# Expert weight prefetch ordering and the lifetime of the expert output staging buffers in a fused layernorm, MoE and attention kernel

A Trainium2 kernel in raw Bass, reviewed for correctness before it was run.

## The reference

~~~python
import numpy as np
import jax
import jax.numpy as jnp
def _softmax(x, axis=-1):
    return jax.nn.softmax(x, axis=axis)
def _gelu(x):
    return jax.nn.gelu(x, approximate=True)
def _silu(x):
    return jax.nn.silu(x)
def _sigmoid(x):
    return jax.nn.sigmoid(x)
def _layernorm(x, axis=-1, eps=1e-05):
    m = jnp.mean(x, axis=axis, keepdims=True)
    v = jnp.var(x, axis=axis, keepdims=True)
    return (x - m) / jnp.sqrt(v + eps)
def _scatter_add(tgt, idx, src, axis=0):
    return tgt.at[idx].add(src)
def _segment_sum(src, seg, n):
    return jax.ops.segment_sum(src, seg, n)
kernel_name = 'mk_prb_d1_jaxref_r4_fb2474'
def setup_inputs(seed: int=0):
    np.random.seed(seed)
    _w = jnp.asarray
    def _L0_attn_setup():
        import jax, jax.numpy as jnp
        import numpy as np
        B, S, E = (2, 512, 256)
        H, D = (16, 64)
        def _attention(q, k, v):
            dtype = q.dtype
            logits = jnp.einsum('bqhd,bkhd->bhqk', q.astype(jnp.float32), k.astype(jnp.float32))
            logits = logits / jnp.sqrt(jnp.float32(q.shape[-1]))
            mask = jnp.tril(jnp.ones((q.shape[1], q.shape[1]), dtype=jnp.bool_))
            neg = jnp.asarray(-0.7 * jnp.finfo(logits.dtype).max, dtype=logits.dtype)
            logits = jnp.where(mask, logits, neg)
            probs = jax.nn.softmax(logits, axis=-1).astype(dtype)
            return jnp.einsum('bhqk,bkhd->bqhd', probs, v)
        key = jax.random.key(seed)
        k1, k2, k3 = jax.random.split(key, 3)
        x = jax.random.normal(k1, (B, S, E), dtype=jnp.float32)
        w_qkv = jax.random.normal(k2, (E, H, 3 * D), dtype=jnp.float32) * 0.01
        w_out = jax.random.normal(k3, (H, D, E), dtype=jnp.float32) * 0.01
        return {'x': x, 'w_qkv': w_qkv, 'w_out': w_out}
    _L0_attn_in = _L0_attn_setup()
    def _L0_ffn_setup():
        import jax, jax.numpy as jnp
        import numpy as np
        E = 8
        K = 2
        CAP_FACTOR = 1.0
        key = jax.random.key(seed)
        k0, k1, k2, k3 = jax.random.split(key, 4)
        B, S, M, H = (4, 512, 256, 1024)
        x = jax.random.normal(k0, (B, S, M), jnp.float32)
        wg = jax.random.normal(k1, (M, E), jnp.float32) * 0.02
        w1 = jax.random.normal(k2, (E, M, H), jnp.float32) * 0.02
        b1 = jnp.zeros((E, H), jnp.float32)
        w2 = jax.random.normal(k3, (E, H, M), jnp.float32) * 0.02
        b2 = jnp.zeros((E, M), jnp.float32)
        return {'x': x, 'wg': wg, 'w1': w1, 'b1': b1, 'w2': w2, 'b2': b2}
    _L0_ffn_in = _L0_ffn_setup()
    _d = {'L0_attn_x': _L0_attn_in['x'], 'L0_attn_w_qkv': _L0_attn_in['w_qkv'], 'L0_attn_w_out': _L0_attn_in['w_out'], 'L0_ffn_wg': _L0_ffn_in['wg'], 'L0_ffn_w1': _L0_ffn_in['w1'], 'L0_ffn_b1': _L0_ffn_in['b1'], 'L0_ffn_w2': _L0_ffn_in['w2'], 'L0_ffn_b2': _L0_ffn_in['b2']}
    _x0 = _d['L0_attn_x']
    _d['L0_attn_x'] = jax.random.normal(jax.random.fold_in(jax.random.key(seed), 1), (8, 1024, 256), dtype=_x0.dtype)
    del _x0
    return _d
def reference(L0_attn_x, L0_attn_w_qkv, L0_attn_w_out, L0_ffn_wg, L0_ffn_w1, L0_ffn_b1, L0_ffn_w2, L0_ffn_b2):
    def _L0_attn_ref(x, w_qkv, w_out):
        import jax, jax.numpy as jnp
        import numpy as np
        B, S, E = (2, 512, 256)
        H, D = (16, 64)
        def _attention(q, k, v):
            dtype = q.dtype
            logits = jnp.einsum('bqhd,bkhd->bhqk', q.astype(jnp.float32), k.astype(jnp.float32))
            logits = logits / jnp.sqrt(jnp.float32(q.shape[-1]))
            mask = jnp.tril(jnp.ones((q.shape[1], q.shape[1]), dtype=jnp.bool_))
            neg = jnp.asarray(-0.7 * jnp.finfo(logits.dtype).max, dtype=logits.dtype)
            logits = jnp.where(mask, logits, neg)
            probs = jax.nn.softmax(logits, axis=-1).astype(dtype)
            return jnp.einsum('bhqk,bkhd->bqhd', probs, v)
        qkv = jnp.einsum('bse,ehd->bshd', x, w_qkv)
        q, k, v = jnp.split(qkv, 3, axis=-1)
        out = _attention(q, k, v)
        return jnp.einsum('bshd,hde->bse', out, w_out)
    def _L0_ffn_ref(x, wg, w1, b1, w2, b2):
        import jax, jax.numpy as jnp
        import numpy as np
        E = 8
        K = 2
        CAP_FACTOR = 1.0
        B, S, M = x.shape
        N = B * S
        capacity = int(CAP_FACTOR * K * N // E)
        xt = x.reshape(N, M)
        logits = xt @ wg
        scores = jax.nn.softmax(logits, axis=-1)
        topv, topi = jax.lax.top_k(scores, K)
        topv = topv / jnp.sum(topv, axis=-1, keepdims=True)
        masks = jax.nn.one_hot(topi.T, E, dtype=jnp.int32)
        flat = masks.reshape(K * N, E)
        locs = jnp.cumsum(flat, axis=0) - 1
        pos = jnp.sum(locs * flat, axis=-1).reshape(K, N).T
        valid = pos < capacity
        gate = topv * valid.astype(topv.dtype)
        pos_c = jnp.where(valid, pos, 0)
        xk = xt[:, None, :] * valid[..., None].astype(xt.dtype)
        disp = jnp.zeros((E, capacity, M), xt.dtype)
        disp = disp.at[topi, pos_c].add(xk)
        h = jax.nn.relu(jnp.einsum('ecm,emh->ech', disp, w1) + b1[:, None, :])
        y = jnp.einsum('ech,ehm->ecm', h, w2) + b2[:, None, :]
        out = jnp.sum(gate[..., None] * y[topi, pos_c], axis=1)
        return out.reshape(B, S, M)
    x = L0_attn_x
    xn = _layernorm(x, axis=-1)
    x = x + _L0_attn_ref(xn, L0_attn_w_qkv, L0_attn_w_out) + _L0_ffn_ref(xn, L0_ffn_wg, L0_ffn_w1, L0_ffn_b1, L0_ffn_w2, L0_ffn_b2)
    return x
_drawn_inputs = setup_inputs
def setup_inputs(seed=0):
    import zlib
    import numpy as np
    out = dict(_drawn_inputs(seed))
    spreads = {'L0_ffn_b1': (0.0, 0.308), 'L0_ffn_b2': (0.0, 0.1)}
    factors = {'L0_attn_w_qkv': 8.0, 'L0_attn_w_out': 8.0}
    for name, (base, spread) in spreads.items():
        noise = np.random.default_rng([zlib.crc32(name.encode()), seed]).standard_normal(out[name].shape)
        drawn = base * np.exp(spread * noise) if base else spread * noise
        out[name] = jnp.asarray(drawn.astype(out[name].dtype))
    for name, factor in factors.items():
        out[name] = (out[name] * factor).astype(out[name].dtype)
    return out
~~~

## The kernel before

This version failed with a semaphore race:

~~~text
SemaphoreRace: SP (I-1377) increments semaphore 113:s_wload from 48 to 64 and is not ordered after PE (I-2533)'s wait for it >= 48, which can be met by SP (I-953) (incremented it to 16), SP (I-954) (incremented it to 32), SP (I-1371) (incremented it to 48) and also by SP (I-954) (incremented it to 32), SP (I-1371) (incremented it to 48) and this update: on hardware the wait may pass after either.
~~~

Parts that the change does not touch are left out, as marked.

~~~python
from contextlib import ExitStack
import numpy as np
import concourse.bass as bass
from concourse import mybir
F32, F32R, BF16 = mybir.dt.float32, mybir.dt.float32r, mybir.dt.bfloat16
U32 = mybir.dt.uint32
ALU, ACT, AX = mybir.AluOpType, mybir.ActivationFunctionType, mybir.AxisListType
P = 128
BATCH, SEQ, MODEL = 8, 1024, 256
TOKENS = BATCH * SEQ
TILES = TOKENS // P
MC = MODEL // P
HEADS, HDIM = 16, 64
PAIRS = HEADS // 2
QT = SEQ // P
EXPERTS, TOPK, HIDDEN = 8, 2, 1024
CAP = TOPK * TOKENS // EXPERTS
SLOTS = EXPERTS * CAP
HC = HIDDEN // P
EPS = 1e-5
QSCALE = HDIM ** -0.5
MASKED = -0.7 * 3.3895314e38
class Count:
    def __init__(self, sem, per, start=0):
        self.sem, self.per, self.start = sem, per, start
    def at(self, n, k):
        return n * self.per + (self.start + k)
def apart(eng, sem):
    eng.sem_inc(sem, 1)
def constants(nc, ctx):
    t = {}
    for name, dt in (("ident", F32), ("below", BF16), ("ones", BF16)):
        t[name] = ctx.enter_context(nc.sbuf_tensor(name, [P, P], dt))
    with ExitStack() as tmp:
        s_set, s_done = (tmp.enter_context(nc.semaphore(n)) for n in ("s_const_set", "s_const"))
# ... lines 36 to 47 left out
def layernorm_and_router(nc, k, x, wg, xn_dram, logits):
    UT, RING = 4, 4
    UNITS = TILES // UT
    ROUNDS = UNITS // RING
    CU = RING // 2
    CT = CU * UT
    COLS = P // UT
    xv = x.rearrange("b s m -> (b s) m").rearrange("(u t p) m -> u p t m", t=UT, p=P)
    xnv = xn_dram.rearrange("(u t p) m -> u p t m", t=UT, p=P)
    with ExitStack() as c:
        sb = lambda n, s, d=F32: c.enter_context(nc.sbuf_tensor(n, s, d))
        ps = lambda n, s: c.enter_context(nc.psum_tensor(n, s, F32))
        sem = lambda n: c.enter_context(nc.semaphore(n))
        two = lambda f: [f(i) for i in range(2)]
        x4 = [sb(f"x4_{i}", [P, UT, MODEL]) for i in range(RING)]
        xn4 = [sb(f"xn4_{i}", [P, UT, MODEL]) for i in range(RING)]
        xT = two(lambda i: sb(f"xT_{i}", [P, UT * MC, P]))
        stats = two(lambda i: sb(f"stats_{i}", [P, CT, 6]))
# ... lines 66 to 74 left out
        pG = two(lambda i: ps(f"pG_{i}", [P, UT, COLS]))
        s_wg, s_wz, s_eps, s_apart = sem("s_wg"), sem("s_wz"), sem("s_eps"), sem("s_apart_ln")
        in_ = [Count(sem(f"s_in{i}"), 16) for i in range(RING)]
        out_ = [Count(sem(f"s_out{i}"), 16, 16) for i in range(RING)]
# ... lines 79 to 91 left out
        DVE_TILES, POOL_TILES = range(UT - 1), range(UT - 1, UT)
# ... lines 93 to 105 left out
        def _(e):
# ... lines 107 to 113 left out
            def body(i, first, last):
                for q in range(RING):
                    u = i * RING + q
                    e.wait_ge(norm.sem, norm.at(u, 1))
                    apart(e, s_apart)
                    e.wait_ge(normp.sem, normp.at(u, 1))
                    apart(e, s_apart)
                    if not last:
                        e.dma_start(x4[q][:], xv[bass.ds(u + RING, 1)].rearrange("u p t m -> (u p) t m")).then_inc(in_[q].sem, 16)
# ... lines 123 to 127 left out
        def _(e):
            e.memset(eps[:], EPS).then_inc(s_eps, 1)
            e.memset(wg_sb[:], 0.0).then_inc(s_wz, 1)
            def aggregate(u, q):
                h, at = q // CU, q % CU * UT
                e.wait_ge(stat.sem, stat.at(u, 1))
                apart(e, s_apart)
                for t in range(at, at + UT):
                    ins = e.bn_aggr(mv[h][:, t, :], stats[h][:, t, :])
# ... lines 137 to 174 left out
        def _(e):
            def body(i, first, last):
                for q in range(RING):
                    u = i * RING + q
                    e.wait_ge(refine.sem, refine.at(2 * i + q // CU, 5))
                    apart(e, s_apart)
                    if not first:
                        e.wait_ge(out_[q].sem, out_[q].at(i - 1, 16))
                        apart(e, s_apart)
                        e.wait_ge(tr.sem, tr.at(u - RING, 1))
                        apart(e, s_apart)
                    normalise(e, q, POOL_TILES, normp)
            rounds(e, body, False)
        @block.scalar
        def _(e):
# ... lines 190 to 196 left out
            def keep(u, b):
                e.wait_ge(gt.sem, gt.at(u, 1))
                apart(e, s_apart)
                e.activation(logits[:, bass.ds(u * UT, UT), :], pG[b][:, :, 0:EXPERTS], ACT.Copy).then_inc(gtc.sem, 1)
            def body(i, first, last):
# ... lines 202 to 257 left out
def route(nc, k, logits, pick, slot_token, prefetch, biases):
    E = EXPERTS
    SLOT_TILES = SLOTS // P
    with ExitStack() as c:
        sb = lambda n, s, d=F32: c.enter_context(nc.sbuf_tensor(n, s, d))
        sem = lambda n: c.enter_context(nc.semaphore(n))
# ... lines 264 to 275 left out
        GT = 2
        GROUPS, MARKS, RING = TILES // GT, GT * TOPK, 4
# ... lines 278 to 283 left out
        pD, pN = (c.enter_context(nc.psum_tensor(n, [P, TOPK, E, TILES], F32)) for n in ("pD", "pN"))
        pS = c.enter_context(nc.psum_tensor("pS", [P, SLOT_TILES], F32))
        s_iota, s_chain, s_exp, s_hot, s_cnt, s_max = (
            sem(n) for n in ("s_iota", "s_chain", "s_exp", "s_hot", "s_cnt", "s_max"))
        s_apart = two(lambda i: sem(f"s_apart_route{i}"))
        low_ = Count(sem("s_low"), 1)
        high_ = Count(sem("s_high"), 1)
# ... lines 291 to 305 left out
        def _(e):
# ... lines 307 to 318 left out
            e.wait_ge(s_iota, 1)
            for j in range(TOPK):
                chain(e.tensor_reduce(top[:, j, :], score[:], AX.X, ALU.max))
                chain(e.tensor_tensor(w[:], score[:], wide(top[:, j, :]), ALU.is_equal))
                chain(e.tensor_tensor(w[:], w[:], ramp[:], ALU.mult))
                chain(e.tensor_reduce(down[:, j, :], w[:], AX.X, ALU.max))
                e.tensor_tensor(hot[:, j], w[:], wide(down[:, j, :]), ALU.is_equal).then_inc(s_hot, 1)
                if j == 0:
                    e.wait_ge(s_hot, 1)
                    chain(e.scalar_tensor_tensor(score[:], hot[:, j], -4.0, score[:], ALU.mult, ALU.add))
            chain(e.tensor_tensor(tot[:], top[:, 0, :], top[:, 1, :], ALU.add))
            chain(e.reciprocal(mx[:], tot[:]))
            for j in range(TOPK):
                e.tensor_tensor(top[:, j, :], top[:, j, :], mx[:], ALU.mult)
            e.wait_ge(s_cnt, 1)
            for j in range(TOPK):
                for x in range(E):
                    init = 0.0 if j == 0 else run[:, 0, x, TILES - 1:TILES]
                    ins = e.tensor_tensor_scan(run[:, j, x, :], pN[:, j, x, :], zeros[:], init, ALU.add, ALU.add)
                chain(ins)
            chain(e.tensor_tensor(rank[:], run[:], pD[:], ALU.add))
            for j in range(TOPK):
                ins = e.tensor_tensor(rank[:, j], rank[:, j], hot[:, j].rearrange("p t e -> p e t"), ALU.mult)
            chain(ins)
            chain(e.tensor_reduce(pos[:], rank[:].rearrange("p j e t -> p j t e"), AX.X, ALU.add))
            chain(e.tensor_scalar(val[:], pos[:], float(CAP), None, ALU.is_lt))
            chain(e.tensor_tensor(pos[:], pos[:], val[:], ALU.mult))
            chain(e.scalar_tensor_tensor(col[:], down[:], -float(CAP), pos[:], ALU.mult, ALU.add))
            row = pick[:, :, 0:TOPK].rearrange("p t j -> p j t")
            chain(e.tensor_scalar(row, col[:], float(E * CAP), None, ALU.add))
            e.tensor_tensor(pick[:, :, TOPK:].bitcast(F32).rearrange("p t j -> p j t"), top[:], val[:], ALU.mult)
            e.tensor_scalar(part[0][:], row, P - 1, None, ALU.bitwise_and)
            chain(e.tensor_scalar(part[1][:], row, P.bit_length() - 1, None, ALU.logical_shift_right))
            e.tensor_copy(slot_low[:].rearrange("p t j -> p j t"), part[0][:])
            chain(e.tensor_copy(high[:], part[1][:]))
            chain(e.scalar_tensor_tensor(high[:], high[:], 1.0, val[:], ALU.add, ALU.mult))
            chain(e.tensor_scalar(slot_high[:].rearrange("p t j -> p j t"), high[:], 1.0, None, ALU.subtract))
            def marks(i, first):
                for b in range(RING):
                    g = RING * i + b
                    if not first:
                        e.wait_ge(added.sem, added.at(g - RING, 1))
                        apart(e, s_apart[0])
                    for slot, at, done_ in ((slot_high, at_high, high_), (slot_low, at_low, low_)):
                        e.tensor_tensor(at[b][:], column[:], slot[:, bass.ds(g * GT, GT), :].rearrange("p t (j o) -> p (t j) o", o=1).to_broadcast([P, MARKS, P]),
                                        ALU.is_equal).then_inc(done_.sem, 1)
            e.wait_ge(s_iota, 2)
            marks(0, True)
            with e.Fori(1, GROUPS // RING) as i:
                marks(i, False)
            e.wait_ge(added.sem, added.at(GROUPS - 1, 1))
            e.tensor_copy(slot_token[:], pS[:])
        @block.scalar
        def _(e):
            e.wait_ge(s_max, 1)
            e.activation(ex[:].rearrange("p a b -> p (a b)"), w[:].rearrange("p a b -> p (a b)"), ACT.Exp).then_inc(s_exp, 1)
            e.wait_ge(s_iota, 2)
            def puts(i, first):
                for b in range(RING):
                    g = RING * i + b
                    if not first:
                        e.wait_ge(added.sem, added.at(g - RING, 1))
                        apart(e, s_apart[1])
                    e.wait_ge(high_.sem, high_.at(g, 1))
                    apart(e, s_apart[1])
                    for t in range(GT):
                        ms = slice(t * TOPK, (t + 1) * TOPK)
                        ins = e.activation(put[b][:, ms, :], at_high[b][:, ms, :], ACT.Copy,
                                           scale=token[:, bass.ds(g * GT + t, 1)])
                    ins.then_inc(put_.sem, 1)
            puts(0, True)
            with e.Fori(1, GROUPS // RING) as i:
                puts(i, False)
        @block.tensor
        def _(e):
            for j in range(TOPK):
                e.wait_ge(s_hot, j + 1)
                flat = lambda t: t[:, j].rearrange("p e t -> p (e t)")
                by_expert = hot[:, j].rearrange("p t e -> p e t")
                e.matmul(flat(pD), k["below"][:], by_expert, start=True, stop=True)
                ins = e.matmul(flat(pN), k["ones"][:], by_expert, start=True, stop=True)
            ins.then_inc(s_cnt, 1)
            def add(i, first, last):
                for b in range(RING):
                    g = RING * i + b
                    e.wait_ge(low_.sem, low_.at(g, 1))
                    e.wait_ge(put_.sem, put_.at(g, 1))
                    for m in range(MARKS):
                        ins = e.matmul(pS[:], at_low[b][:, m, :], put[b][:, m, :], start=(first and b == 0 and m == 0),
                                       stop=(last and b == RING - 1 and m == MARKS - 1))
                    ins.then_inc(added.sem, 1)
            add(0, True, False)
            with e.Fori(1, GROUPS // RING - 1) as i:
                add(i, False, False)
            add(GROUPS // RING - 1, False, True)
def weight_loads(nc, ctx, w1, b1, w2):
    sb = lambda n, s, d=F32: ctx.enter_context(nc.sbuf_tensor(n, s, d))
    t = {"w1": sb("w1_0", [P, MC, HIDDEN]), "w2": sb("w2_0", [P, HC, MODEL]), "b1r": sb("b1r", [EXPERTS * HC, P]),
         "rows": ctx.enter_context(nc.sbuf_tensor("rows", [P, 1], U32)),
         **{n: ctx.enter_context(nc.semaphore(n)) for n in ("s_wload", "s_b1", "s_rows")}}
    def first(e):
        e.dma_start(t["w1"][:], w1[0].rearrange("(c p) h -> p c h", p=P)).then_inc(t["s_wload"], 16)
        e.dma_start(t["w2"][:], w2[0].rearrange("(c p) m -> p c m", p=P)).then_inc(t["s_wload"], 16)
    def biases(e):
        e.iota(t["rows"][:], [[0, 1]], base=0, channel_multiplier=1).then_inc(t["s_rows"], 1)
        e.wait_ge(t["s_rows"], 1)
        e.indirect_dma_start(t["b1r"][:], None, b1.rearrange("e (h p) -> (e h) p", p=P),
                             bass.IndirectOffsetOnAxis(ap=t["rows"][0:EXPERTS * HC, 0:1], axis=0)).then_inc(t["s_b1"], 16)
    return t, first, biases
class Start:
    TILES = QT + 1
    def __init__(self, nc, ctx, w_qkv, xn_dram):
        sb = lambda n, s, d=F32: ctx.enter_context(nc.sbuf_tensor(n, s, d))
        sem = lambda n: ctx.enter_context(nc.semaphore(n))
        self.wr = sb("wr", [P, MC * 2, 2 * HDIM])
        self.wh, self.wl = (sb(f"w{n}", [P, MC * 2, 2 * HDIM], F32R) for n in "hl")
        self.wvr = sb("wvr", [P, MC, 4, HDIM])
        self.wvh, self.wvl = (sb(f"wv{n}", [P, MC, 4 * HDIM], F32R) for n in "hl")
        self.late = sb("late", [P, SEQ], BF16)
        self.per = SEQ // MODEL
        self.pr = [sb(f"pr{i}", [P, SEQ]) for i in range(-(-self.TILES // self.per))]
        self.wv = w_qkv.rearrange("(c p) (g h) d -> g p c h d", p=P, h=2)
        self.wvv = w_qkv.rearrange("(c p) (g h) d -> g p c h d", p=P, h=4)
        self.xnv = xn_dram.rearrange("(t p) m -> t p m", p=P)
        self.raw_q = self.wr[:, :, 0:HDIM]
        self.wr_ = [self.wr[:, 2 * m:2 * m + 2].rearrange("p h (k d) -> p k h d", k=2) for m in range(MC)]
        self.wh_, self.wl_ = ([w[:, 2 * m:2 * m + 2].rearrange("p k (h d) -> p k h d", h=2) for m in range(MC)]
                              for w in (self.wh, self.wl))
        self.s_w, self.s_whi, self.s_wlo, self.s_late = (sem(f"s_start_{n}") for n in ("w", "whi", "wlo", "late"))
        self.s_xn = [sem(f"s_start_xn{i}") for i in range(len(self.pr))]
        self.s_yst = [sem(f"s_yst{i}") for i in range(4)]
    def load(self, e):
        for m in range(MC):
            e.dma_start(self.wr[:, 2 * m:2 * m + 2], self.wv[0][:, m, :, 0:2 * HDIM]).then_inc(self.s_w, 16)
            e.dma_start(self.wvr[:, m], self.wvv[0][:, m, :, 2 * HDIM:]).then_inc(self.s_w, 16)
        for i, room in enumerate(self.pr):
            n = min(self.per, self.TILES - self.per * i)
            e.dma_start(room[:, 0:n * MODEL].rearrange("p (t m) -> p t m", m=MODEL),
                        self.xnv[self.per * i:self.per * i + n].rearrange("t p m -> p t m")).then_inc(self.s_xn[i], 16)
    def split(self, e):
        flat = lambda w: w.rearrange("p a b -> p (a b)")
        e.memset(self.late[:], 0.0).then_inc(self.s_late, 1)
        e.wait_ge(self.s_late, 1)
        e.affine_select(self.late[:, SEQ - P:], self.late[:, SEQ - P:], [[-1, P]], ALU.is_ge, -MASKED, base=0,
                        channel_multiplier=1).then_inc(self.s_late, 1)
        e.wait_ge(self.s_w, 64)
        e.tensor_scalar(self.raw_q, self.raw_q, -QSCALE, 1.0, ALU.mult, ALU.mult).then_inc(self.s_whi, 1)
        for m in range(MC):
            e.tensor_scalar(self.wvh[:, m], flat(self.wvr[:, m]), 1.0, 1.0, ALU.mult, ALU.mult).then_inc(self.s_whi, 1)
        e.wait_ge(self.s_whi, 1 + MC)
        for m in range(MC):
            e.tensor_scalar(self.wh_[m], self.wr_[m], 1.0, 1.0, ALU.mult, ALU.mult).then_inc(self.s_whi, 1)
        e.wait_ge(self.s_whi, 1 + 2 * MC)
        for m in range(MC):
            e.tensor_tensor(self.wl_[m], self.wr_[m], self.wh_[m].bitcast(F32), ALU.subtract).then_inc(self.s_wlo, 1)
        for m in range(MC):
            e.tensor_tensor(self.wvl[:, m], flat(self.wvr[:, m]), self.wvh[:, m].bitcast(F32), ALU.subtract).then_inc(self.s_wlo, 1)
def experts(nc, k, xn_dram, slot_token, raw, w1_dram, w2_dram, b2, y_dram, start_of_next):
    GS = 512
    GROUPS = SLOTS // GS
    PER = CAP // GS
    GT = GS // P
    with ExitStack() as c:
        sb = lambda n, s, d=F32: c.enter_context(nc.sbuf_tensor(n, s, d))
        ps = lambda n, s: c.enter_context(nc.psum_tensor(n, s, F32))
        sem = lambda n: c.enter_context(nc.semaphore(n))
        two = lambda f: [f(i) for i in range(2)]
        idx = two(lambda i: sb(f"idx{i}", [P, GT], U32))
        xg = two(lambda i: sb(f"xg{i}", [P, GT, MODEL]))
        xT = two(lambda i: sb(f"xT{i}", [P, MC, GS]))
        b1r, s_b1 = raw["b1r"], raw["s_b1"]
        w1 = [raw["w1"], sb("w1_1", [P, MC, HIDDEN])]
        w2 = [raw["w2"], sb("w2_1", [P, HC, MODEL])]
        b1T = sb("b1T", [P, EXPERTS * HC])
        b1c = two(lambda i: sb(f"b1c{i}", [P, HC]))
        b2c = two(lambda i: sb(f"b2c{i}", [P, MODEL]))
        hT = two(lambda i: sb(f"hT{i}", [P, HC, GS]))
        yb = [sb(f"yb{i}", [P, MODEL]) for i in range(GT)]
        pX = two(lambda i: ps(f"pX{i}", [P, GS]))
        pH = [ps(f"pH{i}", [P, GS]) for i in range(4)]
        pY = two(lambda i: ps(f"pY{i}", [P, MODEL]))
        s_b1t, s_b1c0 = sem("s_b1t"), sem("s_b1c0")
        s_apart = two(lambda i: sem(f"s_apart_ffn{i}"))
        wload = Count(raw["s_wload"], 48)
        bias = Count(sem("s_bias"), 1)
        staged = Count(sem("s_staged"), 1)
        gat = two(lambda i: Count(sem(f"s_gat{i}"), 16 * GT))
        tX = Count(sem("s_tX"), 1)
        xt = Count(sem("s_xt"), 1)
        fH = Count(sem("s_fH"), HC)
        rl = Count(sem("s_rl"), HC)
        fY = Count(sem("s_fY"), GT)
        yv = Count(sem("s_yv"), GT)
        yst = [Count(s, 16) for s in start_of_next.s_yst]
        block = c.enter_context(nc.Block())
        NE = EXPERTS // 2
        row = lambda v, e: v[bass.ds(e, 1)]
        def loop(eng, body):
            body(0, True, False)
            with eng.Fori(1, NE - 1) as i:
                body(i, False, False)
            body(NE - 1, False, True)
        w1v = w1_dram.rearrange("e (c p) h -> e p c h", p=P)
        w2v = w2_dram.rearrange("e (c p) m -> e p c m", p=P)
        yv_d = y_dram.rearrange("(s p) m -> s p m", p=P)
        @block.sync
        def _(e):
            def load_w(x, q):
                e.dma_start(w1[q][:], row(w1v, x).rearrange("e p c h -> (e p) c h")).then_inc(wload.sem, 16)
                e.dma_start(w2[q][:], row(w2v, x).rearrange("e p c h -> (e p) c h")).then_inc(wload.sem, 16)
                e.dma_start(b2c[q][:], row(b2, x).to_broadcast([P, MODEL])).then_inc(wload.sem, 16)
            e.dma_start(b2c[0][:], b2[0:1].to_broadcast([P, MODEL])).then_inc(wload.sem, 16)
            def body(i, first, last):
                for par in range(2):
                    x = 2 * i + par
                    for g in range(PER):
                        sg, q = PER * x + g, g % 2
                        if first and par == 0 and g == 0:
                            for b in range(2):
                                apart(e, s_apart[1])
                                e.wait_ge(gat[b].sem, gat[b].at(0, 16 * GT))
                        if last and par == 1 and g == 1:
                            start_of_next.load(e)
                        for t in range(GT):
                            if first and par == 0 and g == 0:
                                continue
                            e.wait_ge(yv.sem, yv.at(sg - 1, t + 1))
                            apart(e, s_apart[1])
                            e.dma_start(row(yv_d, (sg - 1) * GT + t).rearrange("s p m -> (s p) m"), yb[t][:]).then_inc(yst[t].sem, 16)
                        if g == 0 and not (last and par == 1):
                            apart(e, s_apart[1])
                            load_w(x + 1, 1 - par)
            loop(e, body)
            for t in range(GT):
                e.wait_ge(yv.sem, yv.at(GROUPS - 1, t + 1))
                e.dma_start(yv_d[(GROUPS - 1) * GT + t], yb[t][:]).then_inc(yst[t].sem, 16)
        @block.gpsimd
        def _(e):
            def gather(sg, half, q, first=False):
                if not first:
                    e.wait_ge(gat[q].sem, gat[q].at(half - 1, 16 * GT))
                    apart(e, s_apart[0])
                    e.wait_ge(tX.sem, tX.at(sg - 2, 1))
                    apart(e, s_apart[0])
                e.tensor_copy(idx[q][:], slot_token[:, bass.ds(sg * GT, GT)]).then_inc(staged.sem, 1)
                e.wait_ge(staged.sem, staged.at(sg, 1))
                apart(e, s_apart[0])
                for t in range(GT):
                    e.indirect_dma_start(xg[q][:, t, :], None, xn_dram,
                                         bass.IndirectOffsetOnAxis(ap=idx[q][:, t:t + 1], axis=0)).then_inc(gat[q].sem, 16)
            gather(0, 0, 0, True)
            gather(1, 0, 1, True)
            def body(i, first, last):
                for par in range(2):
                    x = 2 * i + par
                    for g in range(PER):
                        sg = PER * x + g
                        if not (last and par == 1 and g >= PER - 2):
                            gather(sg + 2, i * PER + (par * PER + g) // 2 + 1, g % 2)
            loop(e, body)
            start_of_next.split(e)
        @block.tensor
        def _(e):
            def rows(sg, half, q, first=False):
                e.wait_ge(gat[q].sem, gat[q].at(half, 16 * GT))
                if not first:
                    e.wait_ge(xt.sem, xt.at(sg - 1, 1))
                for m in range(MC):
                    for t in range(GT):
                        ins = e.transpose(pX[m][:, t * P:(t + 1) * P], xg[q][:, t, m * P:(m + 1) * P], k["ident"][:])
                ins.then_inc(tX.sem, 1)
            def up(sg, par, q, hc, first):
                if hc == 0:
                    e.wait_ge(xt.sem, xt.at(sg, 1))
                if not (first and hc < 4):
                    e.wait_ge(rl.sem, rl.at(sg, hc - 3))
                ws = slice(hc * P, (hc + 1) * P)
                for m in range(MC):
                    ins = e.matmul(pH[hc % 4][:], w1[par][:, m, ws], xT[q][:, m, :], start=(m == 0), stop=(m == MC - 1))
                ins.then_inc(fH.sem, 1)
            def down(sg, par, q, t, first):
                if t == 0:
                    e.wait_ge(rl.sem, rl.at(sg, HC))
                if not (first and t < 2):
                    e.wait_ge(yv.sem, yv.at(sg, t - 1))
                ts_ = slice(t * P, (t + 1) * P)
                for hc in range(HC):
                    ins = e.matmul(pY[t % 2][:], hT[q][:, hc, ts_], w2[par][:, hc, :], start=(hc == 0), stop=(hc == HC - 1))
                ins.then_inc(fY.sem, 1)
            e.wait_ge(s_b1, 16)
            e.transpose(pY[0][:, 0:EXPERTS * HC], b1r[:], k["ident"][0:EXPERTS * HC, 0:EXPERTS * HC]).then_inc(s_b1t, 1)
            rows(0, 0, 0, True)
            e.wait_ge(s_b1c0, 1)
            def body(i, first, last):
                for par in range(2):
                    x = 2 * i + par
                    for g in range(PER):
                        sg = PER * x + g
                        start = first and par == 0 and g == 0
                        for hc in range(HC):
                            if g == 0 and hc == 0:
                                e.wait_ge(wload.sem, wload.at(x, 48))
                            up(sg, par, g % 2, hc, start)
                            if hc == 2 and not (last and par == 1 and g == PER - 1):
                                rows(sg + 1, i * PER + (par * PER + g + 1) // 2, (g + 1) % 2)
                            if hc % 2 and not start:
                                down(sg - 1, par if g else 1 - par, (g + 1) % 2, hc // 2,
                                     first and par == 0 and g == 1)
            loop(e, body)
            for t in range(GT):
                down(GROUPS - 1, 1, 1, t, False)
        @block.scalar
        def _(e):
            e.wait_ge(s_b1t, 1)
            e.activation(b1T[:], pY[0][:, 0:EXPERTS * HC], ACT.Copy).then_inc(s_b1c0, 1)
            def body(i, first, last):
                for par in range(2):
                    x = 2 * i + par
                    e.wait_ge(s_b1c0, 1)
                    e.activation(b1c[par][:], b1T[:, bass.ds(x * HC, HC)], ACT.Copy).then_inc(bias.sem, 1)
                    e.wait_ge(bias.sem, bias.at(x, 1))
                    for g in range(PER):
                        sg, q = PER * x + g, g % 2
                        for hc in range(HC):
                            e.wait_ge(fH.sem, fH.at(sg, hc + 1))
                            if hc == 0 and not (first and par == 0 and g < 2):
                                e.wait_ge(fY.sem, fY.at(sg - 2, GT))
                            e.activation(hT[q][:, hc, :], pH[hc % 4][:], ACT.Relu, bias=b1c[par][:, hc:hc + 1]).then_inc(rl.sem, 1)
            loop(e, body)
        @block.vector
        def _(e):
            def rows(sg, q, first=False):
                e.wait_ge(tX.sem, tX.at(sg, 1))
                if not first:
                    e.wait_ge(fH.sem, fH.at(sg - 2, HC))
                for m in range(MC):
                    ins = e.tensor_copy(xT[q][:, m, :], pX[m][:])
                ins.then_inc(xt.sem, 1)
            def down(sg, par, t, first):
                e.wait_ge(fY.sem, fY.at(sg, t + 1))
                if not first:
                    e.wait_ge(yst[t].sem, yst[t].at(sg - 1, 16))
                if first and t == 0:
                    e.wait_ge(wload.sem, wload.at(0, 48))
                e.tensor_tensor(yb[t][:], pY[t % 2][:], b2c[par][:], ALU.add).then_inc(yv.sem, 1)
            rows(0, 0, True)
            def body(i, first, last):
                for par in range(2):
                    x = 2 * i + par
                    for g in range(PER):
                        sg, q = PER * x + g, g % 2
                        start = first and par == 0 and g == 0
# ... lines 671 to 675 left out
            loop(e, body)
            for t in range(GT):
                down(GROUPS - 1, 1, t, False)
def attention_and_sum(nc, k, x, xn_dram, w_qkv, w_out, pick, y_dram, out, start):
    UNITS = BATCH * PAIRS
    STEPS, LAG, RING = 2 * QT, 6, 8
    HALF = 512
    HT = HALF // P
    GQ = 2 * P
    GROUPS = SEQ // GQ
    PART = 8
    PARTS = [-(-(2 * g + 2) // PART) for g in range(GROUPS)]
    AHEAD = Start.TILES
    VW = 4 * HDIM
# ... lines 690 to 692 left out
    WIDE = STEPS - STEPS // GROUPS
    BL = 32
    QUARTERS = P // BL
    CH = [[b for b in (min(HT, s // 2 + 1), s // 2 + 1 - HT) if b > 0] for s in range(WIDE)]
    FIRST_CH = [sum(len(x) for x in CH[:s]) for s in range(WIDE + 1)]
    CHUNKS = FIRST_CH[WIDE]
    assert all(FIRST_CH[4 * g] % 2 == 0 for g in range(GROUPS))
    KEPT_BY_ACT = {1, 10, 11, 13, 15}
    KEPT_BY_DVE = set(range(CHUNKS)) - KEPT_BY_ACT
    STEP_OF = {'p0': 0, 'v0': 1, 'xn': 1, 'v1': 4, 'p1': 6, 'p2': 6, 'p3': 6, 'o2': 9, 'o3': 12, 'o0': 14, 'o1': 15}
    BANK_OF = {'p0': 0, 'p1': 1, 'p2': 0, 'p3': 2, 'o2': 2, 'xn': 0, 'v0': 2, 'o3': 2, 'v1': 0, 'o0': 2, 'o1': 2}
    SHORT = 2 * HT
    BEFORE = ["p0", "p1", "p2", "p3", "v0", "v1"]
    BY_ACT = {"p0", "p1", "p2", "p3", "xn", "v0", "v1"}
    BY_DVE = {"p0", "p1", "p2", "p3", "xn", "o0", "o1", "o2", "o3"}
    POOL_AT = {'place0': 2, 'place1': 3, 'fetch0': 5, 'fetch1': 6, 'weigh': 9, 'add': 11, 'total': 15, 'split_w': 7, 'split_wv': 5}
# ... lines 709 to 722 left out
    with ExitStack() as c:
        sb = lambda n, s, d=F32: c.enter_context(nc.sbuf_tensor(n, s, d))
        ps = lambda n, s: c.enter_context(nc.psum_tensor(n, s, F32))
        sem = lambda n: c.enter_context(nc.semaphore(n))
# ... lines 727 to 737 left out
        xnh, xnl = (sb(f"xn{n}", [P, 2 * QT, MC, P], F32R) for n in "hl")
        xnt = sb("xnt", [P, MODEL])
        wr, wh, wl, wvr, wvh, wvl = start.wr, start.wh, start.wl, start.wvr, start.wvh, start.wvl
        woh, wol = (sb(f"wo{n}", [P, PAIRS, MODEL], F32R) for n in "hl")
        res = sb("res", [P, QT, MODEL])
        yg = two(lambda j: sb(f"yg{j}", [P, MODEL]))
        sel = sb("sel", [P, 4], U32)
        S = two(lambda i: ps(f"S{i}", [P, SEQ]))
        T = two(lambda i: ps(f"T{i}", [P, HALF]))
        O = ps("O", [P, GQ])
# ... lines 748 to 759 left out
        with ExitStack() as pre:
            psem = lambda n: pre.enter_context(nc.semaphore(n))
            s_tr, s_hi, s_lo = (psem(n) for n in ("s_ptr", "s_phi", "s_plo"))
            CT = start.per
            raw_xn = [pr[t // CT][:, t % CT * MODEL:(t % CT + 1) * MODEL] for t in range(AHEAD)]
            bank = [T[0], T[1], W0, S[0]]
            block = pre.enter_context(nc.Block())
# ... lines 767 to 779 left out
            def _(e):
                for t in range(AHEAD):
                    e.wait_ge(s_tr, t + 1)
                    e.activation(flat(xnh[:, t]), bank[t % 4][:, 0:MODEL], ACT.Copy).then_inc(s_hi, 1)
            @block.vector
            def _(e):
                for t in range(AHEAD):
                    e.wait_ge(s_hi, t + 1)
                    e.tensor_tensor(flat(xnl[:, t]), bank[t % 4][:, 0:MODEL], flat(xnh[:, t]).bitcast(F32),
                                    ALU.subtract).then_inc(s_lo, 1)
            @block.gpsimd
# ... lines 791 to 819 left out
        SQUARE_LAG = 3
        squaring = lambda n, s: (n, s - SQUARE_LAG) if s >= SQUARE_LAG else (n - 1, s - SQUARE_LAG + STEPS)
        AFTER = [13, 14, 19, 27]
# ... lines 823 to 829 left out
        OH_LATER, OL_LATER = 0, 0
        before = lambda n, s, d: (n, s - d) if s >= d else (n - 1, s - d + STEPS)
        ALL = [(n, s) for n in range(UNITS) for s in range(STEPS)]
        END = [(UNITS, s) for s in range(16)]
# ... lines 834 to 898 left out
        def _(e):
# ... lines 900 to 923 left out
            def turn_xn(n):
                W = work_bank("xn")
# ... lines 926 to 929 left out
            def out_project(n, name):
# ... lines 931 to 935 left out
                for t in range(2):
                    ts_ = slice(t * P, (t + 1) * P)
                    for i, (os_, ws) in enumerate(((oh, woh), (oh, wol), (ol, woh))):
                        ins = e.matmul(W[:, t * MODEL:(t + 1) * MODEL], os_[g % 2][:, ts_], ws[:, of % PAIRS, :],
                                       start=(i == 0), stop=(i == 2))
                return ins
# ... lines 942 to 996 left out
            def values(n, g, part):
# ... lines 998 to 1010 left out
                KT = 2 * g + 2
# ... lines 1012 to 1048 left out
        def _(e):
# ... lines 1050 to 1054 left out
            def work(n, name):
                W = work_bank(name)
                e.wait_ge(filled.sem, filled.at(n, name))
                if name == "xn":
                    ins = e.activation(xnh[:, (n + AHEAD) % (2 * QT)].rearrange("p m c -> p (m c)"), W[:, 0:MODEL], ACT.Copy)
                elif name[0] == "v":
                    i, pair = int(name[1]) + 2 * ((n + 1) % 2), (n + 1) // 2
# ... lines 1062 to 1093 left out
        def _(e):
# ... lines 1095 to 1109 left out
            def work(n, name):
                W = work_bank(name)
# ... lines 1112 to 1115 left out
                if name == "xn":
                    slot = (n + AHEAD) % (2 * QT)
                    ins = e.tensor_tensor(xnl[:, slot].rearrange("p m c -> p (m c)"), W[:, 0:MODEL],
                                          xnh[:, slot].rearrange("p m c -> p (m c)").bitcast(F32), ALU.subtract)
                elif name[0] == "o":
# ... lines 1121 to 1251 left out
def program(nc, x, w_qkv, w_out, wg, w1, b1, w2, b2, out):
    xn_dram = nc.dram_tensor("xn", (TOKENS, MODEL), F32).ap()
    y_dram = nc.dram_tensor("y", (SLOTS, MODEL), F32).ap()
    with ExitStack() as c:
        k = constants(nc, c)
        pick = c.enter_context(nc.sbuf_tensor("pick", [P, TILES, 4], U32))
        start = Start(nc, c, w_qkv, xn_dram)
        with ExitStack() as c1:
            slot_token = c1.enter_context(nc.sbuf_tensor("slot_token", [P, SLOTS // P], U32))
            raw, first_weights, biases = weight_loads(nc, c1, w1, b1, w2)
            with ExitStack() as c2:
                logits = c2.enter_context(nc.sbuf_tensor("logits", [P, TILES, EXPERTS], F32))
# ... lines 1264 to 1267 left out
_INS = ["L0_attn_x", "L0_attn_w_qkv", "L0_attn_w_out", "L0_ffn_wg", "L0_ffn_w1", "L0_ffn_b1", "L0_ffn_w2", "L0_ffn_b2"]
def kernel(**inputs):
# ... lines 1270 to 1273 left out
    for name in _INS:
        a = np.ascontiguousarray(inputs[name])
        arrays[f"in_{name}"] = a
        args.append(nc.dram_tensor(f"in_{name}", a.shape, mybir.dt.from_np(a.dtype), kind="ExternalInput").ap())
    out = nc.dram_tensor("out", (BATCH, SEQ, MODEL), F32, kind="ExternalOutput").ap()
# ... lines 1279 to 1282 left out
~~~

## The change

The expert phase streams each expert's weights two deep on the SP queue and counts their arrival on one semaphore, `s_wload`. The change makes SP hold the prefetch of expert 1 until the tensor engine has finished its first up-projection chunk, so the first three loads have been consumed as a complete set before the count moves on. It also moves the four `yb` output staging tiles into `Start`, beside their store semaphores, so the last stores to `y_dram` can drain while attention begins.

~~~diff
--- before.py
+++ after.py
@@ -445,8 +445,9 @@
         self.wh_, self.wl_ = ([w[:, 2 * m:2 * m + 2].rearrange("p k (h d) -> p k h d", h=2) for m in range(MC)]
                               for w in (self.wh, self.wl))
         self.s_w, self.s_whi, self.s_wlo, self.s_late = (sem(f"s_start_{n}") for n in ("w", "whi", "wlo", "late"))
         self.s_xn = [sem(f"s_start_xn{i}") for i in range(len(self.pr))]
+        self.yb = [sb(f"yb{i}", [P, MODEL]) for i in range(4)]
         self.s_yst = [sem(f"s_yst{i}") for i in range(4)]
     def load(self, e):
         for m in range(MC):
             e.dma_start(self.wr[:, 2 * m:2 * m + 2], self.wv[0][:, m, :, 0:2 * HDIM]).then_inc(self.s_w, 16)
@@ -492,9 +493,9 @@
         b1T = sb("b1T", [P, EXPERTS * HC])
         b1c = two(lambda i: sb(f"b1c{i}", [P, HC]))
         b2c = two(lambda i: sb(f"b2c{i}", [P, MODEL]))
         hT = two(lambda i: sb(f"hT{i}", [P, HC, GS]))
-        yb = [sb(f"yb{i}", [P, MODEL]) for i in range(GT)]
+        yb = start_of_next.yb
         pX = two(lambda i: ps(f"pX{i}", [P, GS]))
         pH = [ps(f"pH{i}", [P, GS]) for i in range(4)]
         pY = two(lambda i: ps(f"pY{i}", [P, MODEL]))
         s_b1t, s_b1c0 = sem("s_b1t"), sem("s_b1c0")
@@ -536,8 +537,10 @@
                         if first and par == 0 and g == 0:
                             for b in range(2):
                                 apart(e, s_apart[1])
                                 e.wait_ge(gat[b].sem, gat[b].at(0, 16 * GT))
+                            apart(e, s_apart[1])
+                            e.wait_ge(fH.sem, fH.at(0, 1))
                         if last and par == 1 and g == 1:
                             start_of_next.load(e)
                         for t in range(GT):
                             if first and par == 0 and g == 0:
~~~

## The check

The check is the build for the chip, then a run in the instruction-level simulator with its race detector on. The run must end, and the outputs must be finite and agree with the reference within bounds. The ways it can end:

A. it passes
B. a data race: two accesses to the same memory (SBUF, PSUM or DRAM) that nothing orders, a PSUM bank conflict among them
C. a semaphore race: a wait that different increments can meet, or an increment or clear that is not ordered with a wait and can change what the wait sees
D. deadlock or hang: instructions wait on each other for ever, whether the build finds the cycle, the simulator stops, or the run times out
E. NaN or inf turns up in an output or on the way
F. wrong values: finite, but they differ from the reference by more than the check allows
G. a read of memory that was never written or still holds another tile's data, or an access out of bounds
H. the build refuses the kernel: no space, an operand or instruction that the hardware rules do not allow, or a check of the builder such as low-precision accumulation
I. the chip stops the program with an error

## The review, before the run

**`s_wload`, expert 0.** Three DMAs make up 48: `w1_0` and `w2_0` from `first`, then `b2c[0]`. PE waits `wload.at(0, 48)` = 48 before `up(0, ...)`. The old fault was that `load_w(1, 1)` could add 16 while one of the three was still in flight. As the Trainium skill's "DMA: Bandwidth & Descriptors" says, completions of DMAs sharing a semaphore can fill one another's count.

SP now waits `fH.at(0, 1)` = 0*8+1 = 1. The first increment of `fH` comes from the `hc == 0` matmul, which PE issues after its wait for 48. All three increments therefore precede the one to 64, and the reported pair is ordered.

**`s_wload`, later experts.** CAP = 2048, so PER = 4 and GROUPS = 32. `load_w(2, 0)` follows SP's waits for `yv.at(3, 1..4)`, up to 16. Those need `down(3, ...)`, which PE issues at sg = 4 after its wait for 96. The same chain holds on every later trip, through the total of 384. It also protects the reuse of `w1[q]`, `w2[q]` and `b2c[q]`, because `yv` follows the last reader of each.

**`s_wload`, the DVE wait.** This is the least trusted semaphore place. `if first and t == 0: e.wait_ge(wload.sem, wload.at(0, 48))` runs at sg = 1, when the expert 1 loads may already have raised the count to 96. SP is not ordered after this wait.

The wait is still unambiguous. The increment to 64 is causally after the first three, so no set containing it can leave one of them out. DVE has also learned of all three through `fY.at(0, 1)`. The earlier error text lists alternative sets, so a checker that respects causality should accept this.

**`gat`.** SP's wait for 64 on each parity is likewise not ordered before `gather(2)` and `gather(3)`. Those gathers follow Pool's own wait for 64, so again no alternative set exists.

**Deadlock.** The first `fH` needs `s_b1`, `gat[0]`, `s_b1c0`, `xt` and wload 48. Their producers are the earlier bias gather, Pool's first gather, ACT, DVE's `rows(0, 0, True)` and SP DMAs issued before `loop(e, body)`. None needs `load_w(1)`, so there is no cycle. Expert 1 is first used at sg = 4, so the delay is harmless.

**`yb`.** DVE writes `yb[t]` after `yst[t].at(sg - 1, 16)`, and SP stores it after `yv.at(sg - 1, t + 1)`. The four final stores are issued after the loop and nothing in the experts block waits for them. Under the old scope their source could be handed to attention while still being read. `Start` outlives `experts`, so that reuse is closed. GT = 4 matches four tiles, with the same shape and dtype, and the names are declared once.

**Space.** The move adds 4 x 1 KiB per partition outside experts. Experts itself is unchanged. Attention's visible tensors come to about 91 KiB: constants 1, `pick` 1, `Start` 30, `xnh`/`xnl` 32, `xnt` 1, `woh`/`wol` 16, `res` 8, `yg` 2. The q, k, v and probability tiles are in omitted lines. The Trainium skill's SBUF page gives about 208 KiB usable. The previous version built, so only a slack below 4 KiB would break it. This cannot be closed from the text.

**Prefetch for attention.** `s_w` takes four DMAs and is waited at 64. `s_whi` counts 1+2+2 against waits of 3 and 5. Every target lives in `Start`. `split` runs after Pool's loop and inside the block.

**Attention's read of `y_dram`.** It must wait for each `yst` at 512. Those lines are not shown and the change does not touch them.

**Numerics.** No arithmetic changes.

**Least trust:** the unseen attention side, meaning its SBUF total and its `s_yst` waits, then the DVE wait on `s_wload`.

Chances: A 63, B 9, C 11, D 3, E 1, F 4, G 2, H 6, I 1.

Forecast: A

## The result

The version passed the check. It also gave the right result on a Trainium2 chip.

## Why

**The first prefetch against PE's wait.** The run before named this pair. SP's increment from 48 to 64 was not ordered after PE's wait for 48, and that wait could be met by two of the three first loads together with the new one.

The cause is in the first trip. For `first and par == 0 and g == 0` the store loop does `continue`, so SP skipped every `yv` wait and reached `load_w(x + 1, 1 - par)` with nothing from PE behind it.

The new line `e.wait_ge(fH.sem, fH.at(0, 1))` supplies the order. `fH` has `HC` = 8 per group, so the value is 0*8 + 1 = 1. PE adds that first increment with `ins.then_inc(fH.sem, 1)` in `up(0, ...)` at `hc == 0`, which stands after `e.wait_ge(wload.sem, wload.at(x, 48))`. When SP passes, PE's wait for 48 has passed, and only the first three loads could have met it. The earlier run and this one decide the point: the report is gone.

**Later prefetches.** At x = 1, sg = 4, SP waits for `yv` 13 to 16 before `load_w(2, 0)`. Value 13 needs `down(3, ...)` on PE, which comes after PE's wait for 96. The same waits show that the last readers of `w1[0]`, `w2[0]` and `b2c[0]` are done. Seven calls of 48 plus the first 48 give 384, and PE's last wait is 7*48 + 48 = 384.

**DVE's wait on the same semaphore.** DVE waits for 48 while expert 1's loads may already be counting. It first waits `fY.at(0, 1)`, which PE reaches only after its own wait for 48. All three first increments are therefore behind DVE's wait, whatever else has been added. The check accepted it.

**No cycle from the new wait.** In SP's code the three first loads stand before the wait and `load_w(1, 1)` stands after it. In PE's code the first `up` needs 48 only; expert 1's 96 is first asked for at sg = 4. The new wait therefore depends on nothing that SP holds back.

**`yb`.** SP's last four stores from `yb[t]` come after its loop, and nothing shown in the experts block waits for them. Held by `Start`, the tiles keep their addresses while attention begins. Inside the loop, DVE's `yst[t].at(sg - 1, 16)` and SP's `yv.at(sg - 1, t + 1)` order write and store both ways.

**Slips that would break it (not run).** `fH.at(0, 0)` is 0, passes at once and leaves the old race. Placing the wait after the `load_w` line does the same. `fH.at(PER, 1)` = 33 could never be met: the `up` that makes it stands after PE's wait for 96, and the loads that make 96 stand after SP's wait.

**Not settled.** The two edits ran together, and the run before reports only the semaphore race. No run shows that `yb` in its old scope raced, or that the move was needed. How much SBUF was left is not shown. Attention's waits on `s_yst` are among the lines left out; the pass says they suffice in this version.

## On a chip

The race detector judges the ordering of the waits, while a chip run shows one timing of the DMA completions; the Trainium skill's "DMA: Bandwidth & Descriptors" says that two DMAs in flight on one semaphore can fill one another's count. This version also gave the right result on a Trainium2 chip, as the result states. Neither that run nor any other shown tells whether the version before would have failed on one.

## The review in hindsight

The forecast of A was right. The deciding step was "All three increments therefore precede the one to 64", reached by computing `fH.at(0, 1)` = 1 and placing that increment after PE's wait for 48. The review then looked for the same fault elsewhere and closed DVE's wait through `fY.at(0, 1)`, which the pass bears out.

There is one real gap, on space. The review summed only the attention phase. `program` creates `Start` before the inner scopes, so the four `yb` tiles now also lie under layernorm and routing, whose totals were not counted. The build accepted them.

The statement that the old scope let attention reuse the tiles "while still being read" fits the code shown, but the lines of attention left out could hold a wait that comes before the reuse, and no run above shows the fault.

## What to carry to other kernels

When several DMAs share a semaphore and a wait asks for their sum, check that the next increment is issued only after that wait has passed, or that its issuer or the waiter already knows all the earlier ones have landed. Look hardest at the first trip of a peeled loop, where a `continue` may skip the very waits that give the order on every later trip. When adding such a wait, take its value in numbers and follow its producer back, to be sure that it does not need what the waiting engine has yet to issue.
